# A change to a kernel

A Trainium2 kernel in raw Bass. Each change is traced through the code before it is run; then its result is given, and at the end why.

## The inputs

From the reference program:

~~~python
kernel_name = 'mk_cond_resid_d2_seqx_r4_e79b26'
~~~

The reference program's inputs, by name, type and shape:

~~~text
x: float32 [2, 1024, 256]
cond_1024: float32 [2, 256]
L0_cond_W_in: float32 [256, 256]
L0_cond_b_in: float32 [256]
L0_cond_Wih0: float32 [768, 256]
L0_cond_Whh0: float32 [768, 256]
L0_cond_bih0: float32 [768]
L0_cond_bhh0: float32 [768]
L0_cond_Wih1: float32 [768, 256]
L0_cond_Whh1: float32 [768, 256]
L0_cond_bih1: float32 [768]
L0_cond_bhh1: float32 [768]
L0_cond_W_out: float32 [256, 256]
L0_cond_b_out: float32 [256]
L0_cond_W_gate: float32 [256, 256]
L0_cond_b_gate: float32 [256]
L1_cond_router_W: float32 [512, 8]
L1_cond_router_bias: float32 [8]
L1_cond_w1: float32 [256, 512]
L1_cond_w3: float32 [256, 512]
L1_cond_w2: float32 [512, 256]
L1_cond_W1e: float32 [8, 256, 256]
L1_cond_W2e: float32 [8, 256, 256]
~~~

## The kernel

This version passes the check below.

~~~python
from contextlib import ExitStack
import concourse.bass as bass
from concourse import mybir
from concourse.alu_op_type import AluOpType as ALU
ACT = mybir.ActivationFunctionType
AX = mybir.AxisListType
F32 = mybir.dt.float32
P = 128
B, T, D = 2, 1024, 256
KT = D // P
NQ = 4
U = D // NQ
UB = U // 32
NGATE = 4
CH = 16
ROWS = CH * B
BODY = 4 * CH
LAG = CH + 4
ELT = 3
PITCH = ROWS * UB * ELT
OWN = B * UB * ELT
DIAG = PITCH + OWN
HS, E, HE = 512, 8, 256
TG = BODY * B
MLAG = BODY + LAG + 4
SH = HS // P
UNITS = [("s", i) for i in range(SH)] + [("e", i) for i in range(E)]
TSTEP = 2 * BODY
HALF = TSTEP // 2
DVE_STEP = ("r_t", "hnz_t", "pre_n", "omz2", "zh2", "h")
ACT_STEP = ("r", "z", "n")
def bias_placed(j):
    assert BIAS_STEPS[-1] < j
    return act_at(BIAS_STEPS[-1], "n")
def dve_at(j, what):
    return len(DVE_STEP) * j + DVE_STEP.index(what) + 1
def act_at(j, what):
    return len(ACT_STEP) * j + ACT_STEP.index(what) + 1
BIAS_STEPS = range(1, 1 + NGATE)
def projection_pieces():
    return {8: (0, 0), 10: (0, 1), 0: (1, 0), 2: (1, 1)}
class Mixture:
    def __init__(self):
        self.ops = {k: [] for k in ("pe", "act", "dve", "pool")}
        self.when, self.value, self.engine = {}, {}, {}
    def add(self, engine, name, waits, issue, beside=False):
        pieces = projection_pieces()
        busy = lambda h: engine == "pe" and h % 2 == 0 and (h // 2 + MLAG) % CH in pieces
        last = self.ops[engine][-1][0] if self.ops[engine] else -1
        h = max([self.when[w] + 1 for w in waits] + [last + (0 if beside else 1)])
        while busy(h):
            h += 1
        assert h < TSTEP, (name, h)
        done_before = [n for n, e in self.engine.items() if e == engine and self.when[n] // HALF == h // HALF]
        self.when[name], self.engine[name], self.value[name] = h, engine, len(done_before) + 1
        self.ops[engine].append((h, name, waits, issue))
    def half(self, name):
        return self.when[name] // HALF
    def total(self, engine, half):
        return sum(1 for n, e in self.engine.items() if e == engine and self.half(n) == half)
    def past_half(self, engine, half):
        mine = [o for o in self.ops[engine] if o[0] // HALF == half]
        late = [k for k, o in enumerate(mine) if any(self.half(w) != half for w in o[2])]
        return max(late, default=0) + 1
    def past_slot(self, half):
        at = [[o[0] for o in self.ops[k] if o[0] // HALF == half][self.past_half(k, half) - 1] for k in ("pe", "act", "dve")]
        return max(at) // 2
def gru_moe_kernel(nc, a, out):
    with ExitStack() as ctx:
        def sb(name, *shape):
            return ctx.enter_context(nc.sbuf_tensor(name, list(shape), F32))
        def sem(name):
            return ctx.enter_context(nc.semaphore(name))
        w_in = sb("w_in", P, KT, D)
        w_x = [sb(f"w_x{l}", P, KT, NQ, 3 * U) for l in range(2)]
        w_h = [sb(f"w_h{l}", P, KT, NQ, 3 * U) for l in range(2)]
        w_b = [sb(f"w_b{l}", P, NQ, NGATE * U) for l in range(2)]
        biases = [sb(f"biases{l}", P, NGATE * U) for l in range(2)]
        w_out = sb("w_out", P, KT, D)
        w_gate = sb("w_gate", P, KT, D)
        w_r = sb("w_r", P, 2 * KT, E)
        w_1 = sb("w_1", P, KT, HS)
        w_3 = sb("w_3", P, KT, HS)
        w_2 = sb("w_2", P, SH, D)
        w_1e = sb("w_1e", P, E, KT, HE)
        w_2e = sb("w_2e", P, E, KT, D)
        b_in = sb("b_in", P, KT)
        b_out = sb("b_out", P, KT)
        b_gate = sb("b_gate", P, KT)
        b_r = sb("b_r", E, 1)
        cond = sb("cond", P, KT, B)
        ones = sb("ones", P, ROWS)
        x_t = sb("x_t", P, KT, T * B)
        mixed = sb("mixed", P, KT, T * B + ROWS)
        hist = sb("hist", P, KT, ROWS + T * B)
        in_bias = sb("in_bias", P, KT, B)
        gate_th = sb("gate_th", P, KT, B)
        gate1 = sb("gate1", P, KT, B)
        b_gate_half = sb("b_gate_half", P, KT)
        r_bias = sb("r_bias", E, B)
        stage = [sb(f"stage{l}", P, KT, ROWS) for l in range(2)]
        slots = [sb(f"slots{l}", P, CH * DIAG) for l in range(2)]
        r_pre = [sb(f"r_pre{l}", P, ROWS, UB) for l in range(2)]
        r_first = [sb(f"r_first{l}", P, 2, ROWS, UB, ELT) for l in range(2)]
        r_second = [[sb(f"r_second{l}_{p}", P, ROWS, UB, ELT) for p in range(2)] for l in range(2)]
        n_scan = [sb(f"n_scan{l}", P, B * UB, ELT) for l in range(2)]
        h_first = [sb(f"h_first{l}", P, B * UB, ELT) for l in range(2)]
        h_second = [sb(f"h_second{l}", P, B * UB, ELT) for l in range(2)]
        z_th = [sb(f"z_th{l}", P, B * UB) for l in range(2)]
        gated = sb("gated", P, KT, TG)
        x2 = sb("x2", P, KT, TG)
        y = sb("y", P, KT, TG)
        NB = TG // 32
        score_th = sb("score_th", E, TG)
        scores = sb("scores", 32, 2, TG)
        by_tok = sb("by_tok", 32, 2, NB, 32)
        gt = sb("gt", 32, NB, E, E)
        ge = sb("ge", 32, NB, E, E)
        lower = sb("lower", 32, E, E)
        rank = sb("rank", 32, NB, E)
        mask = sb("mask", 32, NB, E)
        sel = sb("sel", 32, NB, E)
        denom = sb("denom", 32, NB)
        big = sb("big", 32, NB)
        recip = sb("recip", 32, NB)
        tie = sb("tie", 32, NB)
        comb = sb("comb", 32, NB, 32)
        comb_t = sb("comb_t", 32, TG)
        pick = sb("pick", 32, E, P)
        c_all = sb("c_all", P, E, TG)
        act_t = [sb(f"act_t{i}", P, KT, TG) for i in range(2)]
        mid = sb("mid", P, TG)
        hid = [sb(f"hid{i}", P, KT, TG) for i in range(2)]
        banks = [ctx.enter_context(nc.psum_tensor(f"bank{i}", [P, 512], F32)) for i in range(8)]
        gates = [[banks[2 * l + p] for p in range(2)] for l in range(2)]
        acc = banks[4][:, 0:KT * TG].rearrange("p (m n) -> p m n", m=KT)
        ups = [banks[5 + i][:, 0:2 * TG].rearrange("p (m n) -> p m n", m=2) for i in range(2)]
        misc = banks[7][:, :].rearrange("p (m n) -> p m n", n=TG)
        s_ld = sem("s_ld")
        s_xld = sem("s_xld")
        s_bld = sem("s_bld")
        s_mld = sem("s_mld")
        s_set = sem("s_set")
        s_bias = sem("s_bias")
        s_pick = sem("s_pick")
        s_mps = sem("s_mps")
        s_cps = sem("s_cps")
        s_mix = sem("s_mix")
        s_gate = sem("s_gate")
        s_stg = sem("s_stg")
        s_bps = sem("s_bps")
        s_bsb = sem("s_bsb")
        s_x0 = sem("s_x0")
        s_hist = sem("s_hist")
        KINDS = ("pe", "dve", "act", "pool", "x", "xn", "go")
        sets = [[{k: sem(f"s_{k}{l}_{p}") for k in KINDS} for p in range(2)] for l in range(2)]
        m_sets = [{k: sem(f"m_{k}_{p}") for k in ("pe", "dve", "act", "pool", "out", "go")} for p in range(2)]
        def numbers(semaphores):
            nums = [s.num for s in semaphores.values()]
            assert nums == list(range(nums[0], nums[0] + len(nums)))
            return range(nums[0], nums[0] + len(nums))
        first_loads = [(w_in, "w_in"), (b_in, "b_in"), (cond, "cond"), (w_gate, "w_gate"), (b_gate, "b_gate"), (w_r, "w_r")]
        gru_loads = [(w_x[0], "w_x0"), (w_h[0], "w_h0"), (w_x[1], "w_x1"), (w_h[1], "w_h1")]
        late_loads = [(w_out, "w_out"), (w_1, "w_1"), (w_3, "w_3"), (w_2, "w_2"), (w_1e, "w_1e"), (w_2e, "w_2e"),
                      (b_out, "b_out"), (b_r, "b_r")]
        TB = 512
        NTB = B * T // TB
        def triples(tile):
            return tile[:].rearrange("p c e -> p (c e)")
        def own_rows(tile, j):
            return tile[:, B * j:B * j + B].rearrange("p i b e -> p (i b) e")
        def slot_state(l, j):
            return slots[l][:, j * DIAG:j * DIAG + OWN].rearrange("p (c e) -> p c e", e=ELT)
        def slot_tile(l, j, kt):
            at = j * PITCH + kt * ELT + ELT - 1
            step = UB * ELT
            return slots[l][:, at:at + (B * (j + 1) - 1) * step + 1:step]
        def schedule(s0, n):
            for s in range(s0, s0 + n):
                yield s, (s if s < T else None), (s - LAG if 0 <= s - LAG < T else None)
        def place_biases(pe, l):
            for p in range(2):
                for g in range(NQ):
                    mm = pe.matmul(gates[l][p][32 * g:32 * g + 32, 0:NGATE * U], ones[:, :], w_b[l][:, g, :], start=True, stop=False,
                                   tile_position=(0, 32 * g), skip_group_check=True)
            mm.then_inc(s_bps, 1)
        def project(pe, l, p, kt, last=None):
            for g in range(NQ):
                mm = pe.matmul(gates[l][p][32 * g:32 * g + 32, U:NGATE * U], stage[l][:, kt, :], w_x[l][:, kt, g, :],
                               start=False, stop=False, tile_position=(0, 32 * g), skip_group_check=True)
            if last is not None:
                mm.then_inc(last, 1)
        def recur(pe, l, t):
            p, j = t // CH % 2, t % CH
            s = sets[l][p]
            if j:
                pe.wait_ge(s["dve"], dve_at(j - 1, "h"))
            elif t >= CH:
                pe.wait_ge(sets[l][1 - p]["dve"], dve_at(CH - 1, "h"))
            if j == 0:
                pe.wait_ge(sets[l][1 - p]["xn"], 1)
            if j == CH - 1 and t < T - 1:
                pe.wait_ge(s["go"], 1)
            for kt in range(KT):
                for g in range(NQ):
                    mm = pe.matmul(gates[l][p][32 * g:32 * g + B * (j + 1), 0:3 * U], slot_tile(l, j, kt), w_h[l][:, kt, g, :],
                                   start=False, stop=False, tile_position=(0, 32 * g), skip_group_check=True)
            mm.then_inc(s["pe"], 1)
        def pe_slots(pe, s0, n, base):
            for s, t0, t1 in schedule(s0, n):
                c, j = divmod(s, CH)
                p = c % 2
                if t0 is not None:
                    recur(pe, 0, t0)
                l, kt = projection_pieces().get(j, (None, None))
                if l == 1 and CH <= s < T + CH:
                    if kt == 0:
                        pe.wait_ge(sets[0][p]["pool"], 1)
                        if c > 2:
                            pe.wait_ge(sets[1][p]["act"], bias_placed(j + CH - LAG % CH))
                    project(pe, 1, 1 - p, kt, sets[1][p]["x"] if kt == KT - 1 else None)
                if l == 0 and t0 is not None:
                    if kt == 0:
                        pe.wait_ge(sets[0][p]["pool"], 2)
                        if c:
                            pe.wait_ge(sets[0][p]["act"], bias_placed(j))
                    project(pe, 0, 1 - p, kt, sets[0][p]["x"] if kt == KT - 1 else None)
                mixture_at(pe, "pe", s, 0, base)
                if t1 is not None:
                    recur(pe, 1, t1)
                mixture_at(pe, "pe", s, 1, base)
        def blocks(ap):
            return ap.rearrange("p (b i) -> p b i", i=32)
        def turn_xn(v, l, p):
            v.transpose(r_second[l][p][:, :, :, ELT - 1].rearrange("p i b -> p b i"),
                        blocks(gates[l][p][:, 3 * U:4 * U])).then_inc(sets[l][1 - p]["xn"], 1)
        def dve_step(v, l, t):
            p, j = t // CH % 2, t % CH
            s = sets[l][p]
            v.wait_ge(s["pe"], j + 1)
            if j == 0:
                v.wait_ge(sets[l][1 - p]["xn"], 1)
            if j == CH - 1 and t < T - 1:
                v.wait_ge(s["go"], 1)
            v.transpose(r_pre[l][:].rearrange("p i b -> p b i"), blocks(gates[l][p][:, 2 * U:3 * U])).then_inc(s["dve"], 1)
            v.transpose(r_first[l][:].rearrange("p g i b e -> p e g b i")[:, ELT - 1],
                        gates[l][p][:, 0:2 * U].rearrange("p (g b i) -> p g b i", g=2, i=32)).then_inc(s["dve"], 1)
            v.wait_ge(s["act"], act_at(j, "r"))
            v.wait_ge(s["dve"], dve_at(j, "hnz_t"))
            v.tensor_tensor_scan(triples(n_scan[l]), own_rows(r_first[l][:, 0], j).rearrange("p c e -> p (c e)"),
                                 own_rows(r_second[l][p], j).rearrange("p c e -> p (c e)"), 0.0, ALU.mult, ALU.add)\
                .then_inc(s["dve"], 1)
            v.wait_ge(s["act"], act_at(j, "z"))
            v.tensor_scalar(h_first[l][:, :, 1], z_th[l][:], -1.0, 1.0, ALU.mult, ALU.add).then_inc(s["dve"], 1)
            v.scalar_tensor_tensor(h_second[l][:, :, 1], z_th[l][:], 1.0, slot_state(l, j)[:, :, ELT - 1], ALU.add, ALU.mult)\
                .then_inc(s["dve"], 1)
        def dve_h(v, l, t):
            p, j = t // CH % 2, t % CH
            s = sets[l][p]
            v.wait_ge(s["act"], act_at(j, "n"))
            v.wait_ge(s["dve"], dve_at(j, "zh2"))
            if j == 0:
                v.wait_ge(s["pool"], 1)
            v.tensor_tensor_scan(slot_state(l, (j + 1) % CH).rearrange("p c e -> p (c e)"), triples(h_first[l]),
                                 triples(h_second[l]), 0.0, ALU.mult, ALU.add).then_inc(s["dve"], 1)
        def dve_slots(v, s0, n, base):
            for s, t0, t1 in schedule(s0, n):
                c, j = divmod(s, CH)
                p = c % 2
                if 0 <= s - 1 - LAG < T:
                    dve_h(v, 1, s - 1 - LAG)
                if t0 is not None:
                    dve_step(v, 0, t0)
                    if j == 12:
                        v.wait_ge(sets[0][p]["x"], 1)
                        turn_xn(v, 0, 1 - p)
                if CH <= s < T + CH and j == 3:
                    v.wait_ge(sets[1][p]["x"], 1)
                    turn_xn(v, 1, 1 - p)
                mixture_at(v, "dve", s, 0, base)
                if t0 is not None:
                    dve_h(v, 0, t0)
                if t1 is not None:
                    dve_step(v, 1, t1)
                mixture_at(v, "dve", s, 1, base)
        def act_step(act, l, t):
            p, j = t // CH % 2, t % CH
            s = sets[l][p]
            act.wait_ge(s["dve"], dve_at(j, "r_t"))
            if j == CH - 1 and t < T - 1:
                act.wait_ge(s["go"], 1)
            own = r_pre[l][:, B * j:B * j + B, :].rearrange("p i b -> p (i b)")
            act.activation(own_rows(r_second[l][p], j)[:, :, 0], own, ACT.Tanh, scale=0.5).then_inc(s["act"], 1)
            act.wait_ge(s["dve"], dve_at(j, "hnz_t"))
            act.activation(z_th[l][:], own_rows(r_first[l][:, 1], j)[:, :, ELT - 1], ACT.Tanh, scale=0.5).then_inc(s["act"], 1)
            if CH <= t < T - CH and j in BIAS_STEPS:
                quarter = slice((j - BIAS_STEPS[0]) * U, (j - BIAS_STEPS[0] + 1) * U)
                act.activation(gates[l][1 - p][:, quarter], biases[l][:, quarter], ACT.Identity)
            act.wait_ge(s["dve"], dve_at(j, "pre_n"))
            act.activation(h_second[l][:, :, 0], n_scan[l][:, :, ELT - 1], ACT.Tanh).then_inc(s["act"], 1)
        def act_slots(act, s0, n, base):
            for s, t0, t1 in schedule(s0, n):
                if t0 is not None:
                    act_step(act, 0, t0)
                mixture_at(act, "act", s, 0, base)
                if t1 is not None:
                    act_step(act, 1, t1)
                mixture_at(act, "act", s, 1, base)
        def read_out(pool, l, dst, done):
            by = slots[l][:].rearrange("p (j r) -> p j r", r=DIAG)
            view = dst.rearrange("p k (j b) -> p k j b", b=B)
            for kt in range(KT):
                own = by[:, :, 0:OWN].rearrange("p j (b k e) -> p j b k e", b=B, e=ELT)[:, :, :, kt, ELT - 1]
                pool.tensor_copy(view[:, kt, 0:CH - 1], own[:, 1:CH])
                last = pool.tensor_copy(view[:, kt, CH - 1], own[:, 0])
            last.then_inc(done, 1)
        def pool_slots(pool, s0, n, base):
            for s, t0, t1 in schedule(s0, n):
                c, j = divmod(s, CH)
                p = c % 2
                if j == 0 and s <= T:
                    if s >= CH:
                        pool.wait_ge(sets[0][1 - p]["go"], 1)
                        pool.wait_ge(sets[0][1 - p]["dve"], dve_at(CH - 1, "h"))
                    read_out(pool, 0, stage[1][:], sets[0][p]["pool"])
                    if t0 is not None:
                        pool.tensor_copy(stage[0][:], mixed[:, :, bass.ds(base + (c + 1) * ROWS, ROWS)])\
                            .then_inc(sets[0][p]["pool"], 1)
                if t1 is not None and t1 % CH == 0:
                    cb = t1 // CH
                    pb = cb % 2
                    if t1 >= CH:
                        pool.wait_ge(sets[1][1 - pb]["go"], 1)
                        pool.wait_ge(sets[1][1 - pb]["dve"], dve_at(CH - 1, "h"))
                    read_out(pool, 1, hist[:, :, bass.ds(base + cb * ROWS, ROWS)], sets[1][pb]["pool"])
                if s == T + LAG:
                    pool.wait_ge(sets[1][1]["dve"], dve_at(CH - 1, "h"))
                    read_out(pool, 1, hist[:, :, T * B:], s_hist)
                mixture_at(pool, "pool", s, 0, base)
                mixture_at(pool, "pool", s, 1, base)
        def sp_slots(sp, s0, n, base):
            for s, t0, t1 in schedule(s0, n):
                for l, t in ((0, t0), (1, t1)):
                    if t is not None and t % CH == 0:
                        p = t // CH % 2
                        now = sets[l][p]
                        for k in ("pe", "dve", "act"):
                            sp.wait_ge(now[k], 1)
                        sp.wait_ge(now["pool"], 2 - l)
                        sp.sem_clear(numbers(sets[l][1 - p]))
                        sp.sem_inc(now["go"], 1)
                m = s - MLAG
                if not 0 <= m < T:
                    continue
                if m % BODY == mix.when["y1"] // 2:
                    sp.wait_ge(m_sets[1]["dve"], mix.value["y1"])
                    sp.dma_start(out[:, :, bass.ds(base + m // BODY * TG, TG)], y[:]).then_inc(m_sets[1]["out"], 16)
                    sp.wait_ge(m_sets[1]["out"], 16)
                for half in range(2):
                    if m % BODY != mix.past_slot(half):
                        continue
                    for k in ("pe", "dve", "act"):
                        sp.wait_ge(m_sets[half][k], mix.past_half(k, half))
                    if half == 0:
                        sp.wait_ge(m_sets[half]["pool"], 1)
                    sp.sem_clear(numbers(m_sets[1 - half]))
                    sp.sem_inc(m_sets[half]["go"], 1)
        mix = Mixture()
        def wait_for(eng, name):
            eng.wait_ge(m_sets[mix.half(name)][mix.engine[name]], mix.value[name])
        def mixture_at(eng, engine, s, part, base):
            m = s - MLAG
            if not 0 <= m < T:
                return
            group, h = m // BODY, m % BODY * 2 + part
            for at, name, waits, issue in mix.ops[engine]:
                if at != h:
                    continue
                for w in waits:
                    wait_for(eng, w)
                half = h // HALF
                if name == "out00" and group > 0:
                    eng.wait_ge(m_sets[1]["dve"], mix.value["y1"])
                if name == "gated":
                    eng.wait_ge(*((sets[1][0]["pool"], 1) if group < T // BODY - 1 else (s_hist, 1)))
                if mix.value[name] == mix.total(engine, half) and (group, half) != (T // BODY - 1, 1) \
                        and not (engine == "pool"):
                    eng.wait_ge(m_sets[half]["go"], 1)
                issue(eng, base + group * TG).then_inc(m_sets[half][engine], 1)
        def product(ps, w, x, start, stop):
            return lambda pe, col: pe.matmul(ps, w, x, start=start, stop=stop, skip_group_check=True)
        def feature_tile(w, m):
            return w[:, m * P:(m + 1) * P]
        gated4 = gated[:].rearrange("p k (t b) -> p k t b", b=B)
        mix.add("pool", "gated", (), lambda pool, col: pool.tensor_tensor(
            gated4, hist[:, :, bass.ds(col + ROWS, TG)].rearrange("p k (t b) -> p k t b", b=B),
            gate1[:].unsqueeze(2).to_broadcast([P, KT, BODY, B]), ALU.mult))
        for m in range(KT):
            for kt in range(KT):
                mix.add("pe", f"out{m}{kt}", ("gated",) if m == kt == 0 else (),
                        product(misc[:, m], feature_tile(w_out[:, kt], m), gated[:, kt], m == kt == 0, kt == KT - 1), beside=kt > 0)
        for m in range(KT):
            mix.add("dve", f"x2{m}", (f"out{KT - 1}{KT - 1}",), lambda v, col, m=m: v.scalar_tensor_tensor(
                x2[:, m], misc[:, m], b_out[:, m:m + 1], x_t[:, m, bass.ds(col, TG)], ALU.add, ALU.add))
        for kt in range(KT):
            mix.add("pe", f"route{kt}", ("x21",), product(misc[0:E, 0], w_r[:, kt], x2[:, kt], kt == 0, kt == KT - 1), beside=kt > 0)
        for b in range(B):
            mix.add("act", f"score{b}", (f"route{KT - 1}",), lambda act, col, b=b: act.activation(
                score_th[:, b::B], misc[0:E, 0, b::B], ACT.Tanh, bias=r_bias[:, b:b + 1], scale=0.5))
        def up(u):
            kind, i = UNITS[u]
            free = () if u < 2 else (f"hid{u - 2}",)
            for h in range(2):
                for kt in range(KT):
                    if kind == "s":
                        w = feature_tile((w_1, w_3)[h][:, kt], i)
                    else:
                        w = feature_tile(w_1e[:, i, kt], h)
                    mix.add("pe", f"up{u}_{h}{kt}", free if h == kt == 0 else (),
                            product(ups[u % 2][:, h], w, x2[:, kt], h == kt == 0, kt == KT - 1))
        def nonlinear(u):
            kind, i = UNITS[u]
            bank, done = ups[u % 2], f"up{u}_{1}{KT - 1}"
            read = () if u < 2 else (f"hid{u - 2}",)
            if kind == "s":
                mix.add("act", f"act{u}", (done,) + read, lambda act, col: act.activation(
                    act_t[u % 2][:, 0], bank[:, 0], ACT.Tanh, scale=0.5))
                mix.add("dve", f"mid{u}", (f"act{u}",), lambda v, col: v.scalar_tensor_tensor(
                    mid[:], act_t[u % 2][:, 0], 1.0, bank[:, 0], ALU.add, ALU.mult))
                freed = () if u < 2 else (f"down{u - 2}",)
                mix.add("dve", f"hid{u}", (f"mid{u}",) + freed, lambda v, col: v.scalar_tensor_tensor(
                    hid[u % 2][:, 0], mid[:], 0.5, bank[:, 1], ALU.mult, ALU.mult))
            else:
                mix.add("act", f"act{u}", (done,) + read, lambda act, col: act.activation(
                    act_t[u % 2][:], bank[:, :], ACT.Gelu))
        def weigh(u):
            kind, i = UNITS[u]
            if kind == "e":
                mix.add("dve", f"hid{u}", (f"act{u}", f"down{u - 2}") + ((f"gates{i}",) if i < 2 else ()), lambda v, col: v.tensor_tensor(
                    hid[u % 2][:], act_t[u % 2][:], c_all[:, i].unsqueeze(1).to_broadcast([P, KT, TG]), ALU.mult))
        def down(u):
            kind, i = UNITS[u]
            tiles = [w_2[:, i]] if kind == "s" else [w_2e[:, i, kt] for kt in range(KT)]
            for k, w in enumerate(tiles):
                for m in range(KT):
                    last = k == len(tiles) - 1 and m == KT - 1
                    name = f"down{u}" if last else f"down{u}_{k}{m}"
                    mix.add("pe", name, (f"hid{u}",) if k == m == 0 else (),
                            product(acc[:, m], feature_tile(w, m), hid[u % 2][:, k], u == k == m == 0, u == len(UNITS) - 1 and last),
                            beside=kind == "s" and m > 0)
        mine = by_tok[:, 1, :, 0:E].unsqueeze(3).to_broadcast([32, NB, E, E])
        other = by_tok[:, 1, :, 0:E].unsqueeze(2).to_broadcast([32, NB, E, E])
        per_expert = [32, NB, E]
        flat = lambda t: t.rearrange("p n e -> p (n e)")
        ROUTE = [
            ("s", "score1", lambda v, col: v.tensor_scalar(scores[0:E, 0], score_th[:], 0.5, 0.5, ALU.mult, ALU.add)),
            ("s_bias", "s", lambda v, col: v.tensor_scalar(scores[0:E, 1], scores[0:E, 0], b_r[:, 0:1], None, ALU.add)),
            ("tok0", "s", lambda v, col: v.transpose(flat(by_tok[:, 0]), scores[:, 0])),
            ("tok1", "s_bias", lambda v, col: v.transpose(flat(by_tok[:, 1]), scores[:, 1])),
            ("gt", "tok1", lambda v, col: v.tensor_tensor(gt[:], other, mine, ALU.is_gt)),
            ("ge", "tok1", lambda v, col: v.tensor_tensor(ge[:], other, mine, ALU.is_ge)),
            ("equal", "ge", lambda v, col: v.tensor_tensor(ge[:], ge[:], gt[:], ALU.subtract)),
            ("before", "equal", lambda v, col: v.tensor_tensor(
                ge[:], ge[:], lower[:].unsqueeze(1).to_broadcast([32, NB, E, E]), ALU.mult)),
            ("count", "before", lambda v, col: v.tensor_tensor(gt[:], gt[:], ge[:], ALU.add)),
            ("rank", "count", lambda v, col: v.tensor_reduce(rank[:], gt[:], AX.X, ALU.add)),
            ("mask", "rank", lambda v, col: v.tensor_scalar(mask[:], rank[:], 1.5, None, ALU.is_lt)),
            ("sel", "mask", lambda v, col: v.tensor_tensor(sel[:], mask[:], by_tok[:, 0, :, 0:E], ALU.mult)),
            ("denom", "sel", lambda v, col: v.tensor_reduce(denom[:], sel[:], AX.X, ALU.add)),
            ("big", "denom", lambda v, col: v.tensor_scalar(big[:], denom[:], 1e-9, None, ALU.is_gt)),
            ("dplus", "denom", lambda v, col: v.tensor_scalar(denom[:], denom[:], 1e-9, None, ALU.add)),
            ("recip", "dplus", lambda v, col: v.reciprocal(recip[:], denom[:])),
            ("tie", "big", lambda v, col: v.tensor_scalar(tie[:], big[:], -0.5, 0.5, ALU.mult, ALU.add)),
            ("scale", "recip", lambda v, col: v.tensor_tensor(recip[:], recip[:], big[:], ALU.mult)),
            ("w_tie", "tie", lambda v, col: v.tensor_tensor(mask[:], mask[:], tie[:].unsqueeze(2).to_broadcast(per_expert), ALU.mult)),
            ("w_sel", "scale", lambda v, col: v.tensor_tensor(sel[:], sel[:], recip[:].unsqueeze(2).to_broadcast(per_expert), ALU.mult)),
            ("comb", "w_sel", lambda v, col: v.tensor_tensor(comb[:, :, 0:E], sel[:], mask[:], ALU.add)),
            ("comb_t", "comb", lambda v, col: v.transpose(comb_t[:], flat(comb[:]))),
        ]
        def route(n):
            for _ in range(n):
                name, after, issue = ROUTE.pop(0)
                mix.add("dve", name, (after,), issue, beside=name in ("tok0", "dplus", "tie", "w_tie"))
        for u in range(SH):
            up(u)
            if u >= 1:
                nonlinear(u - 1)
            route(3)
            if u >= 2:
                down(u - 2)
        nonlinear(SH - 1)
        route(len(ROUTE))
        down(SH - 2)
        down(SH - 1)
        for q in range(2):
            up(SH + q)
        for q in range(2):
            for i in range(4):
                mix.add("pe", f"spread{q}{i}", (f"gates{q - 1}",) if q and i == 0 else ("comb_t",) if i == 0 else (),
                        product(misc[:, i], pick[:, 4 * q + i], comb_t[:], i == 0, True))
            mix.add("act", f"gates{q}", (f"spread{q}3",), lambda act, col, q=q: act.activation(
                c_all[:, 4 * q:4 * q + 4], misc[:, :], ACT.Identity))
            if q == 0:
                nonlinear(SH)
        for u in range(SH + 2, len(UNITS) + 2):
            weigh(u - 2)
            if u - 1 < len(UNITS):
                nonlinear(u - 1)
            down(u - 2)
            if u < len(UNITS):
                up(u)
        for m in range(KT):
            mix.add("dve", f"y{m}", (f"down{len(UNITS) - 1}",), lambda v, col, m=m: v.scalar_tensor_tensor(
                y[:, m], acc[:, m], 1.0 / 3.0, x2[:, m], ALU.mult, ALU.add))
        END = T + MLAG + 1
        def run(eng, slots_of):
            slots_of(eng, 0, 2 * BODY, 0)
            with eng.Fori(0, T // BODY - 2) as k:
                slots_of(eng, 2 * BODY, BODY, k * (BODY * B))
            slots_of(eng, T, END - T, 0)
        block = ctx.enter_context(nc.Block())
        NSET = 4 + 7 * 2
        @block.sync
        def _(sp):
            for t, name in first_loads:
                sp.dma_start(t[:], a[name]).then_inc(s_ld, 16)
            sp.dma_start(x_t[:], a["x_t"]).then_inc(s_xld, 16)
            for t, name in gru_loads:
                sp.dma_start(t[:], a[name]).then_inc(s_bld, 16)
            for l in range(2):
                sp.wait_ge(s_set, NSET)
                sp.dma_start(w_b[l][0:1, :, U:NGATE * U], a[f"b_x{l}"]).then_inc(s_bld, 16)
                sp.dma_start(w_b[l][1:2, :, 0:3 * U], a[f"b_h{l}"]).then_inc(s_bld, 16)
            for t, name in late_loads:
                sp.dma_start(t[:], a[name]).then_inc(s_mld, 16)
            run(sp, sp_slots)
        @block.tensor
        def _(pe):
            pe.wait_ge(s_ld, 16 * len(first_loads))
            for m in range(KT):
                for kt in range(KT):
                    pe.matmul(banks[0][:, B * m:B * m + B], feature_tile(w_gate[:, kt], m), cond[:, kt, :],
                              start=(kt == 0), stop=(kt == KT - 1))
            for kt in range(KT):
                mm = pe.matmul(banks[1][0:E, 0:B], w_r[:, KT + kt, :], cond[:, kt, :], start=(kt == 0), stop=(kt == KT - 1))
            mm.then_inc(s_cps, 1)
            pe.wait_ge(s_xld, 16)
            for i in range(NTB * KT):
                nb, m = divmod(i, KT)
                if i >= 4:
                    pe.wait_ge(s_mix, B * (i - 3))
                for kt in range(KT):
                    mm = pe.matmul(banks[4 + i % 4][:], feature_tile(w_in[:, kt], m), x_t[:, kt, nb * TB:(nb + 1) * TB],
                                   start=(kt == 0), stop=(kt == KT - 1))
                mm.then_inc(s_mps, 1)
            pe.wait_ge(s_bld, 16 * (len(gru_loads) + 4))
            pe.wait_ge(s_gate, KT + 1)
            for l in range(2):
                place_biases(pe, l)
            pe.wait_ge(s_bsb, 1)
            pe.wait_ge(s_stg, 1)
            for kt in range(KT):
                project(pe, 0, 0, kt, s_x0 if kt == KT - 1 else None)
            pe.wait_ge(s_mix, B * NTB * KT)
            pe.wait_ge(s_pick, 1)
            pe.wait_ge(s_mld, 16 * len(late_loads))
            run(pe, pe_slots)
        @block.vector
        def _(v):
            v.memset(ones[:], 1.0).then_inc(s_set, 1)
            v.memset(pick[:], 0.0).then_inc(s_set, 1)
            v.memset(scores[:], 0.0).then_inc(s_set, 1)
            v.memset(comb[:], 0.0).then_inc(s_set, 1)
            for l in range(2):
                v.memset(w_b[l][:], 0.0).then_inc(s_set, 1)
                v.memset(slots[l][:], 0.0).then_inc(s_set, 1)
                v.memset(r_first[l][:, :, :, :, 0], 0.0).then_inc(s_set, 1)
                v.memset(r_first[l][:, :, :, :, 1], 0.5).then_inc(s_set, 1)
                v.memset(h_first[l][:, :, 0], 0.0)
                v.memset(h_first[l][:, :, 2], 0.5).then_inc(s_set, 1)
                v.memset(h_second[l][:, :, 2], 0.0).then_inc(s_set, 1)
                for p in range(2):
                    last = v.memset(r_second[l][p][:, :, :, 1], 0.5)
                last.then_inc(s_set, 1)
            for e in range(E):
                for o in range(E):
                    v.memset(lower[:, e, o:o + 1], 1.0 if o < e else 0.0)
            v.memset(mixed[:, :, T * B:], 0.0)
            v.wait_ge(s_ld, 16 * len(first_loads))
            v.tensor_scalar(b_gate_half[:], b_gate[:], 0.5, None, ALU.mult)
            for b in range(B):
                last = v.tensor_tensor(in_bias[:, :, b], b_in[:], cond[:, :, b], ALU.add)
            last.then_inc(s_bias, 1)
            v.wait_ge(s_gate, KT + 1)
            v.tensor_scalar(gate1[:], gate_th[:], 0.5, 1.5, ALU.mult, ALU.add).then_inc(s_bias, 1)
            for l in range(2):
                v.wait_ge(s_bps, l + 1)
                v.tensor_copy(biases[l][:], gates[l][0][:, 0:NGATE * U]).then_inc(s_bsb, 1)
            v.wait_ge(s_x0, 1)
            turn_xn(v, 0, 0)
            run(v, dve_slots)
        @block.scalar
        def _(act):
            act.wait_ge(s_bias, 1)
            act.wait_ge(s_cps, 1)
            for m in range(KT):
                act.activation(gate_th[:, m, :], banks[0][:, B * m:B * m + B], ACT.Tanh, bias=b_gate_half[:, m:m + 1], scale=0.5)\
                   .then_inc(s_gate, 1)
            act.activation(r_bias[:], banks[1][0:E, 0:B], ACT.Identity, scale=0.5).then_inc(s_gate, 1)
            for i in range(NTB * KT):
                nb, m = divmod(i, KT)
                act.wait_ge(s_mps, i + 1)
                for b in range(B):
                    act.activation(mixed[:, m, nb * TB + b:(nb + 1) * TB:B], banks[4 + i % 4][:, b::B], ACT.Tanh,
                                   bias=in_bias[:, m, b:b + 1]).then_inc(s_mix, 1)
            act.wait_ge(s_gate, KT + 1)
            run(act, act_slots)
        @block.gpsimd
        def _(pool):
            pool.wait_ge(s_set, NSET)
            pool.affine_select(out=pick[:], in_=pick[:], compare_op=ALU.not_equal, fill=1.0, base=0,
                               pattern=[[-1, E], [0, P]], channel_multiplier=1).then_inc(s_pick, 1)
            pool.wait_ge(s_mix, B * KT)
            pool.tensor_copy(stage[0][:], mixed[:, :, 0:ROWS]).then_inc(s_stg, 1)
            pool.wait_ge(s_bias, 2)
            pool.wait_ge(s_x0, 1)
            pool.wait_ge(s_mix, B * NTB * KT)
            run(pool, pool_slots)
def _gate_columns(w, order):
    import numpy as np
    g = w.reshape((3, NQ, U) + w.shape[1:])
    g = np.stack([g[i] for i in order], axis=1)
    return np.moveaxis(g.reshape((NQ, 3 * U) + w.shape[1:]), (0, 1), (-2, -1))
def _state_rows(w):
    return w.reshape((NQ, UB, 32) + w.shape[1:]).swapaxes(1, 2).reshape((P, KT) + w.shape[1:])
def _rows(w):
    return w.reshape((-1, P) + w.shape[1:]).swapaxes(0, 1)
def kernel(**inputs):
    import numpy as np
    import concourse.bacc as bacc
    from concourse.bass_utils import run_bass_kernel_spmd
    i = {k: np.asarray(v) for k, v in inputs.items()}
    R, Z, N = 0, 1, 2
    tok = lambda v: v.transpose(2, 1, 0).reshape(D, T * B)
    arrays = {
        "x_t": _rows(tok(i["x"])), "cond": _rows(i["cond_1024"].T),
        "w_in": _rows(i["L0_cond_W_in"].T), "b_in": _rows(i["L0_cond_b_in"]),
        "w_out": _state_rows(i["L0_cond_W_out"].T), "b_out": _rows(i["L0_cond_b_out"]),
        "w_gate": _rows(_state_rows(i["L0_cond_W_gate"]).swapaxes(0, 1).reshape(D, D).T),
        "b_gate": _state_rows(i["L0_cond_b_gate"]),
        "w_r": _rows(i["L1_cond_router_W"]), "b_r": i["L1_cond_router_bias"].reshape(E, 1),
        "w_1": _rows(i["L1_cond_w1"]), "w_3": _rows(i["L1_cond_w3"]), "w_2": _rows(i["L1_cond_w2"]),
        "w_1e": i["L1_cond_W1e"].reshape(E, KT, P, HE).transpose(2, 0, 1, 3),
        "w_2e": i["L1_cond_W2e"].reshape(E, KT, P, D).transpose(2, 0, 1, 3),
    }
    for l in range(2):
        rows = _state_rows if l else _rows
        arrays[f"w_x{l}"] = rows(_gate_columns(i[f"L0_cond_Wih{l}"], (Z, R, N)))
        arrays[f"w_h{l}"] = _state_rows(_gate_columns(i[f"L0_cond_Whh{l}"], (N, Z, R)))
        arrays[f"b_x{l}"] = _gate_columns(i[f"L0_cond_bih{l}"], (Z, R, N))[None]
        arrays[f"b_h{l}"] = _gate_columns(i[f"L0_cond_bhh{l}"], (N, Z, R))[None]
    arrays = {k: np.ascontiguousarray(v) for k, v in arrays.items()}
    nc = bacc.Bacc("TRN2", target_bir_lowering=False, num_devices=1)
    a = {k: nc.dram_tensor(f"in_{k}", v.shape, F32, kind="ExternalInput").ap() for k, v in arrays.items()}
    out = nc.dram_tensor("out_y", (P, KT, T * B), F32, kind="ExternalOutput").ap()
    gru_moe_kernel(nc, a, out)
    r = run_bass_kernel_spmd(nc, [{f"in_{k}": v for k, v in arrays.items()}], core_ids=[0])
    y = r.results[0]["out_y"]
    return y.reshape(P, KT, T, B).transpose(3, 2, 1, 0).reshape(B, T, D)
~~~

## The check

Each version is built for the chip and then run in the instruction-level simulator with its race detector on. The run must end, and the outputs must be finite and agree with the reference within bounds. A version can fail by a data race, a semaphore race, a deadlock, NaN or inf, wrong values, a read of memory that it has not written, or a refusal by the build. The simulator fills memory that was never written with NaN and refuses most reads of bytes that still belong to an earlier tile.

## Change 1, to the kernel above

~~~diff
--- before.py
+++ after.py
@@ -246,7 +246,6 @@
             v.transpose(r_first[l][:].rearrange("p g i b e -> p e g b i")[:, ELT - 1],
                         gates[l][p][:, 0:2 * U].rearrange("p (g b i) -> p g b i", g=2, i=32)).then_inc(s["dve"], 1)
             v.wait_ge(s["act"], act_at(j, "r"))
-            v.wait_ge(s["dve"], dve_at(j, "hnz_t"))
             v.tensor_tensor_scan(triples(n_scan[l]), own_rows(r_first[l][:, 0], j).rearrange("p c e -> p (c e)"),
                                  own_rows(r_second[l][p], j).rearrange("p c e -> p (c e)"), 0.0, ALU.mult, ALU.add)\
                 .then_inc(s["dve"], 1)
@@ -258,7 +257,6 @@
             p, j = t // CH % 2, t % CH
             s = sets[l][p]
             v.wait_ge(s["act"], act_at(j, "n"))
-            v.wait_ge(s["dve"], dve_at(j, "zh2"))
             if j == 0:
                 v.wait_ge(s["pool"], 1)
             v.tensor_tensor_scan(slot_state(l, (j + 1) % CH).rearrange("p c e -> p (c e)"), triples(h_first[l]),
~~~

### Trace

1. The diff, hunk by hunk.
- Hunk 1, `dve_step`: removes `v.wait_ge(s["dve"], dve_at(j, "hnz_t"))` before the scan into `n_scan[l]`. Touches `s["dve"]`, `r_first[l]`, `r_second[l][p]`, `n_scan[l]`.
- Hunk 2, `dve_h`: removes `v.wait_ge(s["dve"], dve_at(j, "zh2"))` before the scan into `slot_state`. Touches `s["dve"]`, `h_first[l]`, `h_second[l]`, `slots[l]`.
No instruction, shape, increment or allocation changes.

2. Counts. `dve_at(j, what) = 6*j + index + 1`. For j=0: r_t 1, hnz_t 2, pre_n 3, omz2 4, zh2 5, h 6. For j=7: 43 to 48. For j=15: 91 to 96. `act_at`: j=0 gives r 1, z 2, n 3; j=15 gives 46, 47, 48. The six VectorE increments per step match `DVE_STEP` in order: two transposes, the scan, `tensor_scalar`, `scalar_tensor_tensor`, the scan in `dve_h`. Removing waits leaves every count as it was and adds no cycle, so no deadlock follows.

3. Hunk 1: who writes the scan's first input? The second transpose writes `r_first[l][:].rearrange("p g i b e -> p e g b i")[:, ELT - 1]`, that is element 2 for both g, all 32 rows, both b; it raises `s["dve"]` to 6j+2. The scan reads `own_rows(r_first[l][:, 0], j)`: g=0, rows 2j to 2j+1, all three elements, element 2 among them. At t=0 rows 0 and 1; at j=7 rows 14 and 15; at j=15 rows 30 and 31. The read overlaps the write at every step.

4. Does the remaining wait order that pair? Between the two instructions stands only `v.wait_ge(s["act"], act_at(j, "r"))`, value 1 at j=0. In `act_step` the r activation is preceded by `act.wait_ge(s["dve"], dve_at(j, "r_t"))`, value 1: the first transpose only. The line `act.wait_ge(s["dve"], dve_at(j, "hnz_t"))` comes after the r activation and guards z, whose increment is value 2. So `s["act"] >= 1` carries the completion of r_t and not of hnz_t. At j=15 the extra `s["go"]` wait comes from SP, which waited for `now["dve"] >= 1` at the chunk's start; it carries nothing of step 15.

5. Does the engine's own queue order it? The Trainium skill, "VectorE: DVE Perf Modes", states that the drain after a VectorE op does not make a same-engine read-after-write safe: a consecutive op was measured reading stale values, cured by a semaphore or an intervening VectorE op. Here the transpose and the scan are consecutive datapath instructions; the wait between them is on another engine's progress. In practice ScalarE's round trip may cover the transpose's time, but that is timing, and no semaphore edge leads from hnz_t's completion to the scan. Finding: an unordered write and read on `r_first[0]`, first at s=0, t0=0, j=0, and again at every step of both layers.

6. The scan's second input. `r_second[l][p]` element 0 comes from the r activation, covered by the `act_at(j, "r")` wait; element 2 comes from `turn_xn`, covered at j=0 by `sets[l][1 - p]["xn"]`. Neither relied on the removed line. The scan's write to `n_scan[l]` follows ScalarE's earlier read through the previous `dve_h` wait on `act_at(j, "n")`, which remains.

7. Hunk 2: who writes the inputs of the h scan? It reads `triples(h_first[l])` and `triples(h_second[l])`, whole tiles. `h_first[l][:, :, 1]` is written by omz2 (count 4 at j=0), `h_second[l][:, :, 1]` by zh2 (count 5), `h_second[l][:, :, 0]` by the n activation. The remaining wait is `act_at(j, "n")` = 3; that activation waited for `dve_at(j, "pre_n")` = 3, which precedes counts 4 and 5. At j=0 `s["pool"] >= 1` comes from `read_out`, which at s=0 waits on nothing of this step. No edge covers omz2 or zh2.

8. What lies between zh2 and the h scan on VectorE? At s=0, `dve_slots` issues `dve_step(v, 0, 0)`; j is not 12, s < CH, and `mixture_at` returns since m = 0 − 88 < 0 (MLAG = 64+20+4). `dve_h(v, 0, 0)` follows directly. For layer 1 at s=20, `dve_step(v, 1, 0)` ends the slot and `dve_h(v, 1, 0)` opens s=21, again adjacent. A second unordered read-after-write, on `h_first[0]` and `h_second[0]`, later in the same slot than step 5's.

9. Semaphore clears. SP clears `sets[l][1 - p]` after `now["dve"] >= 1`, an increment issued behind all VectorE waits on the older set. Fewer waits on `s["dve"]` give no new pairing of a wait with a clear or an increment.

10. Weighing. The missing edges of steps 5 and 7 exist on every schedule; wrong values would need unlucky timing and come later. The build has nothing new to refuse. The first fault met should be the scan reading `r_first[0]` rows 0 and 1 unordered against the transpose that writes them, at t=0; the forecast is a data race.

Verdict before the run: it fails with a data race (chance of passing: 4 in 100).

### Result

The version failed with a data race.

~~~text
RaceCondition: Single-core race (core 0)
READ(r_first0) without proper synchronization with prior op WRITE(r_first0) which is DVE instruction #96, but this READ is only synchronized with DVE instructions through #95.
Prior Instruction I-4578 : DVE StreamTranspose out=[dt.float32@r_first0_set+2:[[384, 128], [192, 2], [3, 2], [6, 32]]] in=[dt.float32@bank0_set:[[512, 128], [1, 128]]]  update:S[s_dve0_0]++1
Current Instruction I-4580 : DVE TensorScalarPtr wait:S[s_act0_0]>=1 out=[dt.float32@n_scan0_set:[[12, 128], [1, 12]]] in=[dt.float32@r_first0_set:[[384, 128], [1, 12]], 0, dt.float32@r_second0_0_set:[[192, 128], [1, 12]]] op0=AluOpType.mult reverse0=False op1=AluOpType.add reverse1=False apply_transpose=False is_tensor_scalar_addr=False is_scalar_tensor_tensor=True is_tensor_tensor_scan=True negate_second_output=False  update:S[s_dve0_0]++1
~~~

## Trying a fix

Steps 4 and 5 found this: DVE #96 is hnz_t, I-4578, and I-4580, waiting `S[s_act0_0]>=1`, knows only r_t, #95. Step 7's h scan shares the slip. ScalarE must carry both completions: r waits for hnz_t, n for zh2, so VectorE stays without the removed waits.

~~~diff
--- before.py
+++ after.py
@@ -285,15 +285,14 @@
             p, j = t // CH % 2, t % CH
             s = sets[l][p]
-            act.wait_ge(s["dve"], dve_at(j, "r_t"))
+            act.wait_ge(s["dve"], dve_at(j, "hnz_t"))
             if j == CH - 1 and t < T - 1:
                 act.wait_ge(s["go"], 1)
             own = r_pre[l][:, B * j:B * j + B, :].rearrange("p i b -> p (i b)")
             act.activation(own_rows(r_second[l][p], j)[:, :, 0], own, ACT.Tanh, scale=0.5).then_inc(s["act"], 1)
-            act.wait_ge(s["dve"], dve_at(j, "hnz_t"))
             act.activation(z_th[l][:], own_rows(r_first[l][:, 1], j)[:, :, ELT - 1], ACT.Tanh, scale=0.5).then_inc(s["act"], 1)
             if CH <= t < T - CH and j in BIAS_STEPS:
                 quarter = slice((j - BIAS_STEPS[0]) * U, (j - BIAS_STEPS[0] + 1) * U)
                 act.activation(gates[l][1 - p][:, quarter], biases[l][:, quarter], ACT.Identity)
-            act.wait_ge(s["dve"], dve_at(j, "pre_n"))
+            act.wait_ge(s["dve"], dve_at(j, "zh2"))
             act.activation(h_second[l][:, :, 0], n_scan[l][:, :, ELT - 1], ACT.Tanh).then_inc(s["act"], 1)
         def act_slots(act, s0, n, base):
~~~

At j=0 ScalarE waits for 2 before r and 5 before n, so `s["act"]` at 1 and 3 carries the transpose, omz2 and zh2 to both scans. The z increment precedes the wait for 5, so no cycle forms. Increment counts and clears stay as they were, and count 5 still includes pre_n. The remaining risk is a hidden pairing elsewhere that relied on the removed waits; none is visible, so a pass is likely. Chance of passing: 93 in 100.

The patched version passed the check.

The run confirms that both scans are ordered when ScalarE's waits carry the writers; the n hunk was not tested alone, and the patched version was not run on a chip. The fault is cured with more order than needed: r gives up overlap with the second transpose, n with omz2 and zh2. "ScalarE must carry both completions" is too strong: VectorE waits before the scans would also do, but take back the change.

## Why change 1 failed

The rule, as the check applies it: a same-engine read-after-write on VectorE needs an explicit drain or a semaphore edge from the writer's completion, directly or through another engine that waited for it. The Trainium skill, "VectorE: DVE Perf Modes", reports stale reads measured between consecutive ops without a semaphore. One intervening VectorE op removed them there too, but none stands between the two instructions that the message names. Before the change, VectorE's own waits for hnz_t and zh2 protected the scans. A chip is exposed too, unless the ScalarE work that each scan waits for outlasts the writers: the transpose for the first scan, omz2 and zh2 for the second (not run).

The trace in hindsight. Steps 4 and 5 decided it, and they hold: step 4 traced which completion the ScalarE count carries, and step 5 supplied the rule and the place.

The results settle that the detector accepts neither VectorE queue order nor a ScalarE round trip that starts from the first transpose. It does accept one whose r activation waited for the second. The fault of steps 7 and 8, on `h_first` and `h_second`, was never reported, since the check stopped at the earlier pair. The patched version orders that pair too, so its pass does not show what the detector would have said of it alone.

To carry over. When a VectorE wait on the engine's own semaphore is removed because a wait on another engine stands beside it, follow that other count back to the exact VectorE increment it waited for. Compare that with the last writer of each input of the next instruction.
